# A change to a kernel

A Trainium2 kernel in raw Bass. Each change is traced through the code before it is run; then its result is given, and at the end why.

## The inputs

The reference program's inputs, by name, type and shape:

~~~text
L0_attn_x: float32 [4, 256, 256]
L0_attn_q_kernel: float32 [16, 256, 128]
L0_attn_kv_kernel: float32 [2, 8, 256, 128]
L0_attn_out_kernel: float32 [16, 128, 256]
L0_attn_q_norm_scale: float32 [128]
L0_attn_k_norm_scale: float32 [128]
L0_ffn_w_gate: float32 [256, 1024]
L0_ffn_w_up: float32 [256, 1024]
L0_ffn_w_down: float32 [1024, 256]
L1_attn_W_K: float32 [16, 128, 256]
L1_attn_W_Q: float32 [16, 128, 256]
L1_attn_W_V: float32 [16, 128, 256]
L1_attn_W_O: float32 [256, 2048]
L1_ffn_W1: float32 [1024, 256]
L1_ffn_W2: float32 [256, 1024]
L1_ffn_W3: float32 [1024, 256]
~~~

## The kernel

This version passes the check below. Parts that the changes do not touch are left out, as marked.

~~~python
from contextlib import ExitStack
import concourse.bass as bass
from concourse import mybir
F32 = mybir.dt.float32
F32R = mybir.dt.float32r
BF16 = mybir.dt.bfloat16
U8, U16 = mybir.dt.uint8, mybir.dt.uint16
ALU = mybir.AluOpType
ACT = mybir.ActivationFunctionType
P = 128
D = 256
NC = D // P
TOK = 1024
TILES = TOK // P
DH = 128
PAIRS = 8
UNITS = 8 * PAIRS
# ... lines 18 to 22 left out
HIGH = 3.0e38
MASKED = -1.0e30
WA = (1024, 1536)
# ... lines 26 to 38 stand in the diff
WARM_UP = (11, 2, 3)
HI_HI, HI_LO, LO_HI = (0, 0), (0, 1), (1, 0)
PASSES = (HI_HI, HI_LO, LO_HI)
def live(it, c):
    return it is not None or 0 <= c < UNITS
def need(eng, sem, it, c, per=1):
    if it is not None:
        eng.wait_ge(sem, it * (LOOP_STEP * per) + max(c, 1))
    elif c > 0:
        eng.wait_ge(sem, c)
def need_pairs(eng, sem, it, c, per_pair):
    if it is not None:
        eng.wait_ge(sem, it * (2 * per_pair) + c)
# ... lines 52 to 60 stand in the diff
            return ctx.enter_context(nc.sbuf_tensor(name, shape, dt))
        def sem(name):
            return ctx.enter_context(nc.semaphore(name))
        bank = [ctx.enter_context(nc.psum_tensor(f"bank{i}", [P, 512], F32)) for i in range(8)]
        S_BANK, PJ_BANK, TQ_BANK, PT_BANK, O_BANK, OP_BANK = 0, 2, 4, 5, 6, 7
# ... lines 66 to 69 left out
        a_w = [[sb(f"a_{part}{s}", [P, WA_FFN], F32R) for part in ("hi", "lo")] for s in range(2)]
        b_w = [[sb(f"b_{part}{s}", [P, WB_FFN], F32R) for part in ("hi", "lo")] for s in range(2)]
        with ExitStack() as whole:
# ... lines 73 to 75 left out
            last = sb1("hid_last", [P, 4, 512])
            raw_b = sb1("raw_b", [P, 2, WB_FFN])
# ... lines 78 to 98 left out
        def v_plain(L, slot, t):
            if L == 0:
                return v0[:, slot, t, :]
            return v[:, slot, t // 2 if L == 1 and slot == 0 else t, :]
        enc = [sb("enc_hi", [P, 2, TOK], F32R), sb("enc_lo", [P, 2, TOK], F32R)]
        scores = sb("scores", [P, 2, 384])
        probs = sb("probs", [P, 4, 384])
        probs_t = sb("probs_t", [P, 2, 384])
        blocks = sb("blocks", [P, 2, 384])
        arrived = sb("arrived", [P, 4, 384])
        blank = probs[:, 0, :].bitcast(BF16)
        negmax = sb("negmax", [P, 2, 2])
        rowsum = sb("rowsum", [P, 16, 2])
        rinv = sb("rinv", [P, 16, 2])
# ... lines 113 to 143 left out
        encf = [e[:, :, :].rearrange("p h t -> p (h t)").rearrange("p (j t) -> p j t", j=4) for e in enc]
        w2_a = sb("w2_a", [P, 8, D])
        with ExitStack() as first_layer:
            def sb0(name, shape):
                return first_layer.enter_context(nc.sbuf_tensor(name, shape, F32))
            rot_a = sb0("rot_a", [P, 2, 384])
            rot_b = sb0("rot_b", [P, 2, 384])
            cos_t = sb0("cos_t", [P, 2, 3, DH])
# ... lines 152 to 160 stand in the diff
        w2_b = work[:, 0:8 * D].rearrange("p (a d) -> p a d", d=D)
        s_x = [sem(f"x_loaded{i}") for i in range(5)]
        s_ident, s_rope, s_mask = sem("identity_loaded"), sem("rotation_loaded"), sem("masks_loaded")
        s_scl, s_w2 = sem("scales_loaded"), sem("w2_loaded")
        s_zero, s_half, s_scq = (sem(n) for n in ("zero_set", "half_set", "qscale_made"))
        s_sin, s_cos, s_second = (sem(n) for n in ("sin_made", "cos_made", "second_head_tables"))
        ln = {n: sem("ln_" + n) for n in ("stats", "mv", "ve", "r", "xn", "turned", "hi", "lo")}
        names = ("scores", "max", "exp", "rinv", "pt", "ptev", "pv", "ehi", "elo", "op", "opadd0", "opadd",
                 "proj", "vproj", "qkev", "vev", "sq", "ms", "rp", "rot", "radd", "roped", "tq", "tqev",
                 "a0hi", "a0", "ahi", "a", "bhi", "b", "ptlo", "vlo", "qklo", "tqlo")
        at = [{n: sem(f"L{L}_{n}") for n in names} for L in range(2)]
        raw_as = [[sem(f"L{L}_raw_a{s}") for s in range(2)] for L in range(2)]
        raw_bs = [[sem(f"L{L}_raw_b{s}") for s in range(2)] for L in range(2)]
        fnames = ("whi", "w", "gate", "up", "silu", "h", "abs", "cmp", "hs", "hi", "lo", "whi2", "w2", "down", "xadd")
        ff = [{n: sem(f"F{f}_{n}") for n in fnames} for f in range(2)]
        s_late, s_late_hi, s_late_lo = (sem("late_columns_" + n) for n in ("loaded", "high", "low"))
# ... lines 177 to 185 stand in the diff
            first = [("a9", 1, c, c) for c in range(0, main, 512)]
            ps = first + late[1] if f == 0 else late[0] + late[1] + first
            if f == 1:
                ps += [(f"b{s}", s, c, c) for s in range(2) for c in (0, 512)]
            return ps
        pieces = [ffn_pieces(f) for f in range(2)]
        POOL_PIECES = 2
        def pieces_until(f, last):
            return max(i + 1 for i, p in enumerate(pieces[f]) if p[0] == last)
        def need_pieces(eng, f, last):
            n = pieces_until(f, last)
            if f == 0 and n > POOL_PIECES:
                eng.wait_ge(ff[0]["w2"], n - POOL_PIECES)
            else:
                eng.wait_ge(ff[f]["w"], n)
# ... lines 201 to 205 left out
        def ln_dve_ve(dve, st, t):
            dve.wait_ge(ln["mv"], 8 * st + t + 1)
            nc.vector.tensor_scalar(ln_ve[:, t:t + 1], ln_mv[:, t, 1:2], LN_EPS, None, ALU.add).then_inc(ln["ve"], 1)
# ... lines 209 to 229 left out
        def ln_dve_scale(dve, st, t):
            i = 8 * st + t
            dve.wait_ge(ln["r"], i + 1)
            if i >= 4:
                dve.wait_ge(ln["turned"], i - 3)
            nc.vector.tensor_scalar(xn[:, t % 4, :], x[:, t, :], ln_mv[:, t, 0:1], ln_r[:, t:t + 1],
                                    ALU.subtract, ALU.mult).then_inc(ln["xn"], 1)
        def ln_pe(pe, st, t, bk):
            i = 8 * st + t
            pe.wait_ge(ln["xn"], i + 1)
            for c in range(NC):
                mm = pe.transpose(bank[bk][:, c * P:(c + 1) * P], xn[:, t % 4, c * P:(c + 1) * P], ident)
            mm.then_inc(ln["turned"], 1)
        def ln_act(act, st, t, bk):
            i = 8 * st + t
            act.wait_ge(ln["turned"], i + 1)
            src = bank[bk][:, 0:D].rearrange("p (c t) -> p c t", c=NC)
            nc.scalar.copy(xT[0][:, :, t * P:(t + 1) * P], src).then_inc(ln["hi"], 1)
        def ln_dve_lo(dve, st, t, bk):
            i = 8 * st + t
            dve.wait_ge(ln["hi"], i + 1)
            src = bank[bk][:, 0:D].rearrange("p (c t) -> p c t", c=NC)
            nc.vector.tensor_tensor(xT[1][:, :, t * P:(t + 1) * P], src, xT[0][:, :, t * P:(t + 1) * P].bitcast(F32),
# ... lines 253 to 259 stand in the diff
        def pe_scores(pe, L, it, c):
            s = at[L]
            if live(it, c):
                u = c % 8
                b, hh = u // 2, u % 2
                need(pe, s["max"], it, 2 * c - 2, 2)
                lo = it is not None or c >= SPLIT_SCORES
                if L == 0:
                    need(pe, s["tqev"], it, c - hh + 2)
                    if lo:
                        need(pe, s["tqlo"], it, c - hh + 2 - SPLIT_SCORES)
                    q, k = hh, 2
                else:
                    need(pe, s["qkev"], it, c - u + 4 * (b // 2) + 2 * hh + 2)
# ... lines 274 to 276 left out
                ps, ts = bank[S_BANK + c % 2], slice(b * P, (b + 1) * P)
                pe.matmul(ps[:, 0:128], qk1[:, 0, q, ts], qk1[:, 0, k, ts], start=True, stop=True)
                if lo:
                    for i, (l, r) in enumerate(PASSES):
# ... lines 281 to 284 left out
                        mm = pe.matmul(ps[:, 128:384], lhs, rhs, start=i == 0, stop=i == 2)
                else:
                    mm = pe.matmul(ps[:, 128:384], qk1[:, 1, q, ts], qk1[:, :, k, ts], start=True, stop=True)
                mm.then_inc(s["scores"], 1)
        def pe_output(pe, L, it, c):
            s = at[L]
            m = c - 6
            if live(it, m):
                t, slot = m % 8, (m // 8) % 2
                need(pe, s["elo"], it, m - t % 2 + 2)
                if t == 0:
                    need_pairs(pe, s["b"], it, 4 * (m // 8 + 1), 4)
                if m == SECOND_OUTPUT_FROM:
# ... lines 298 to 305 stand in the diff
                        pe.wait_ge(s["vlo"], UNITS // 2)
                    else:
                        pe.wait_ge(s["tqlo"], UNITS - SPLIT_SCORES)
# ... lines 309 to 330 stand in the diff
        def pe_values(pe, L, it, c):
            s = at[L]
            m = c - 3
            if live(it, m):
# ... lines 335 to 354 stand in the diff
            if L == 0:
                m = c + 3
                if live(it, m):
# ... lines 358 to 361 left out
                    for j in range(3):
                        mm = pe.transpose(bank[TQ_BANK][:, j * P:(j + 1) * P], rot_a[:, m % 2, j * P:(j + 1) * P], ident)
                    mm.then_inc(s["tq"], 1)
# ... lines 365 to 367 left out
        def pe_slot(pe, L, it, c):
# ... lines 369 to 379 left out
            if live(it, m):
                t, slot = m % 8, (m // 8) % 2
                if t == 0:
# ... lines 383 to 385 left out
                    else:
                        need_pairs(pe, s["a"], it, 4 * (m // 8), 4)
                if it is None and m < 8 and (L == 1 or m >= 2):
                    ready = m + 1 if L == 0 else 4 * (m // 4 + 1)
                    pe.wait_ge(ln["lo"], 16 * L + ready)
# ... lines 391 to 398 stand in the diff
                    for i, (g, (l, r)) in enumerate(order):
                        if it is None and m < 2 and g == 0:
                            if (l, r) == HI_HI:
                                pe.wait_ge(s["a0hi"], 1)
                            elif (l, r) == HI_LO:
                                pe.wait_ge(s["a0"], 1)
                            elif m == 0:
                                pe_warm_up(pe, WARM_UP[2])
                            pe.wait_ge(ln["lo" if l else "hi"], m + 1)
                        mm = pe.matmul(ps[:, :], xT[l][:, g, t * P:(t + 1) * P], a_w[slot][r][:, g * 512:(g + 1) * 512],
                                       start=i == 0, stop=i == 5)
                else:
# ... lines 411 to 414 left out
                    for i, (g, (l, r)) in enumerate([(g, p) for g in range(NC) for p in PASSES]):
                        mm = pe.matmul(ps[:, :], a_w[slot][l][:, g * 768 + w * P:g * 768 + (w + 1) * P],
                                       xT[r][:, g, half * 512:(half + 1) * 512], start=i == 0, stop=i == 5)
                mm.then_inc(s["proj"], 1)
# ... lines 419 to 423 left out
            if L == 1:
                m = c + 5
                if live(it, m):
                    t, slot = m % 8, (m // 8) % 2
                    if it is None and m < 8:
                        pe.wait_ge(ln["lo"], 16 + 4 * (m // 4 + 1))
                    need(pe, s["vev"], it, m - 1)
                    need_pairs(pe, s["vlo"], it, m // 2, 4)
                    for i, (g, (l, r)) in enumerate([(g, p) for g in range(NC) for p in PASSES]):
                        mm = pe.matmul(v_bank(m)[:, 0:D], xT[l][:, g, t * P:(t + 1) * P],
                                       a_w[slot][r][:, g * 768 + 512:(g + 1) * 768], start=i == 0, stop=i == 5)
                    mm.then_inc(s["vproj"], 1)
            pe_turn_probs(pe, L, it, c)
            pe_values(pe, L, it, c)
# ... lines 438 to 470 stand in the diff
                u = m % 8
                b, hh = u // 2, u % 2
                need(act, s["pv"], it, m + 1)
                need(act, s["op"], it, m - hh - 6)
                nc.scalar.copy(enc[0][:, hh, b * D:(b + 1) * D], bank[O_BANK][:, 0:D]).then_inc(s["ehi"], 1)
        def act_slot(act, L, it, c):
            s = at[L]
# ... lines 478 to 486 stand in the diff
                need(act, s["proj"], it, m + 1)
                if L == 0:
                    need(act, s["ms"], it, m - 1)
                    for a in range(3):
# ... lines 491 to 498 stand in the diff
                    need(act, s["scores"], it, m - t + 4 * half - 4)
                    if it is None and m == 0:
                        act.wait_ge(ff[0]["down"], 8)
                    src = bank[PJ_BANK + m % 2][:, :].rearrange("p (b s d) -> p s b d", b=2, s=2)
                    dst = qk1[:, :, w, half * D:(half + 1) * D].rearrange("p s (b d) -> p s b d", b=2)
                    if it is None and m < SPLIT_SCORES:
                        nc.scalar.copy(dst, src).then_inc(s["qkev"], 1)
                    else:
                        nc.scalar.copy(dst[:, 0, :, :], src[:, 0, :, :])
                        if w % 2 == 0:
                            hi = q_part(0, w // 2)[:, half * D:(half + 1) * D].rearrange("p (b d) -> p b d", b=2)
                            nc.scalar.copy(hi, src[:, 1, :, :]).then_inc(s["qkev"], 1)
                        else:
                            nc.scalar.copy(k_part(0, w // 2, half), bank[PJ_BANK + m % 2][:, :]).then_inc(s["qkev"], 1)
# ... lines 513 to 516 left out
                    need(act, s["pv"], it, m - t % 2 - 14)
                    if it is None and m == 0:
                        act.wait_ge(ff[0]["cmp"], 12)
                    elif it is None and m == 8:
# ... lines 521 to 530 stand in the diff
                if live(it, m):
                    t = m % 8
                    need(act, s["tq"], it, m + 1)
                    need(act, s["scores"], it, m - t % 2 - 6)
                    src = bank[TQ_BANK][:, 0:384].rearrange("p (a t) -> p a t", a=3)
                    ts, odd = slice(t // 2 * P, (t // 2 + 1) * P), t % 2
                    if it is None and m < SPLIT_SCORES:
                        nc.scalar.copy(qk1[:, odd, 0:3, ts], src).then_inc(s["tqev"], 1)
                    else:
                        nc.scalar.copy(k0_parts[:, 0, t * P:(t + 1) * P], src[:, 2, :])
                        if odd:
                            nc.scalar.copy(q_parts[:, 0:2, ts], src[:, 0:2, :]).then_inc(s["tqev"], 1)
                        else:
                            nc.scalar.copy(qk1[:, 0, 0:3, ts], src).then_inc(s["tqev"], 1)
            if L == 0 and it is None and UNITS - 2 <= c < UNITS:
                act_late_hi(act, c - UNITS + 2)
            if c >= TAIL_SLOT:
                act_turned(act, L, it, c - 2)
                if L == 0:
# ... lines 550 to 558 stand in the diff
                                         bias=negmax[:, c % 2, r:r + 1], scale=-1.0,
# ... lines 560 to 579 stand in the diff
            s, m = at[L], c - 4
            if live(it, m):
                w = m % 8
                need(dve, s["ehi"], it, m + 1)
                dst = slice((w // 2) * D, (w // 2 + 1) * D)
                nc.vector.tensor_tensor(enc[1][:, w % 2, dst], bank[O_BANK][:, 0:D], enc[0][:, w % 2, dst].bitcast(F32),
                                        ALU.subtract).then_inc(s["elo"], 1)
        def dve_turned_lo(dve, L, it, m):
# ... lines 588 to 602 stand in the diff
                need(dve, s["scores"], it, c + 1)
                need(dve, s["exp"], it, 2 * c - 2, 2)
                if L == 0:
                    need(dve, s["rp"], it, c - c % 2 + 2)
        def dve_maxima(dve, L, it, c):
            s = at[L]
            if live(it, c):
                b, hh = c % 8 // 2, c % 2
                for r, (c0, c1) in enumerate(((0, 128), (128, 384))):
                    scale = rms_r[:, 2 * b + r, hh:hh + 1] if L == 0 else -float(DH) ** -0.5
# ... lines 613 to 615 left out
        def dve_heads_lo(dve, L, it, c):
            s, m = at[L], c + 2
            if L == 0 and (it is not None or SPLIT_SCORES <= m < UNITS):
                t = m % 8
                ts = slice(t // 2 * P, (t // 2 + 1) * P)
                need(dve, s["tqev"], it, m + 1)
                if t % 2:
                    nc.vector.tensor_tensor(q_parts[:, 2:4, ts], bank[TQ_BANK][:, 0:D].rearrange("p (a t) -> p a t", a=2),
                                            q_parts[:, 0:2, ts].bitcast(F32), ALU.subtract)
                nc.vector.tensor_tensor(k0_parts[:, 1, t * P:(t + 1) * P], bank[TQ_BANK][:, 256:384],
                                        k0_parts[:, 0, t * P:(t + 1) * P].bitcast(F32), ALU.subtract).then_inc(s["tqlo"], 1)
        def dve_slot(dve, L, it, c):
            s = at[L]
            if c < TAIL_SLOT:
                dve_residual(dve, L, it, c, 0)
# ... lines 631 to 636 stand in the diff
                dve_heads_lo(dve, L, it, c)
            else:
                if c < UNITS:
                    if L == 0 and c > TAIL_SLOT:
                        dve_enc_lo(dve, L, it, c)
                    dve_residual(dve, L, it, c, 0)
                    if L == 1 or c == TAIL_SLOT:
                        dve_enc_lo(dve, L, it, c)
# ... lines 645 to 651 left out
            if live(it, m):
                t = m % 8
                if L == 1 and (it is not None or m >= SPLIT_SCORES):
                    need(dve, s["qkev"], it, m + 1)
                    half, w = t // 4, t % 4
                    if w % 2 == 0:
                        cs = slice(half * D, (half + 1) * D)
                        parts = [q_part(i, w // 2)[:, cs].rearrange("p (b d) -> p b d", b=2) for i in range(2)]
                        src = bank[PJ_BANK + m % 2][:, :].rearrange("p (b s d) -> p s b d", b=2, s=2)[:, 1, :, :]
                    else:
                        parts = [k_part(i, w // 2, half) for i in range(2)]
                        src = bank[PJ_BANK + m % 2][:, :]
# ... lines 664 to 671 stand in the diff
                    need(dve, s["tq"], it, m - 1)
                    nc.vector.tensor_tensor(rot_a[:, m % 2, :], ps[:, 0:384],
                                            cos_t[:, t % 2, :, :].rearrange("p a d -> p (a d)"), ALU.mult)
                    if it is None and m < FIRST_MEANS:
                        dve.wait_ge(s["sq"], 3 * m + 3)
                        nc.vector.tensor_tensor(meansq[:, m % 2, :], sumsq[:, m % 2, :], rms_eps[:, :], ALU.add).then_inc(s["ms"], 1)
                    need(dve, s["radd"], it, m - 1)
                    nc.vector.tensor_tensor(
# ... lines 680 to 690 stand in the diff
            nc.gpsimd.tensor_tensor(lo, src, hi.bitcast(F32), ALU.subtract).then_inc(s_lo, 1)
        def pool_slot(pool, L, it, c):
            s = at[L]
            if L == 0:
                m = c + 3
                if live(it, m):
                    t = m % 8
                    if it is not None or m >= FIRST_MEANS:
                        need(pool, s["sq"], it, 3 * m + 3, 3)
                        nc.gpsimd.tensor_tensor(meansq[:, m % 2, :], sumsq[:, m % 2, :], rms_eps[:, :], ALU.add).then_inc(s["ms"], 1)
# ... lines 701 to 704 left out
                    nc.gpsimd.tensor_tensor(rot_a[:, m % 2, :], rot_a[:, m % 2, :], rot_b[:, m % 2, :],
                                            ALU.add).then_inc(s["radd"], 1)
                    need(pool, s["radd"], it, m + 1)
                    need(pool, s["rp"], it, m + 1)
                    nc.gpsimd.tensor_tensor(rot_a[:, m % 2, 256:384], rot_a[:, m % 2, 256:384],
                                            rms_r[:, t, 2:3].broadcast_to([P, DH]), ALU.mult).then_inc(s["roped"], 1)
            m = c + 5
            second = L == 1 and it is None and -2 <= c < 2
            if second or (it is not None or 8 <= m < 64) and m % 2 == 0:
                pair, part = (1, c + 2) if second else (m // 8 + 1, m % 8 // 2)
                w, slot = WA[L] // 4, pair % 2
# ... lines 716 to 730 left out
            if c in FIRST_B if first else (it is not None or -8 <= m < 56) and m % 2 == 0:
                pair, part = (0, FIRST_B.index(c) + 1) if first else (m // 8 + 1, m % 8 // 2)
                pool_b(pool, L, it, pair, part)
        def pool_b(pool, L, it, pair, part):
            s = at[L]
            w, slot = WB // 4, pair % 2
# ... lines 737 to 753 left out
        def pe_gate_up(pe, f, k, tiles=range(4)):
# ... lines 755 to 757 left out
            for j in tiles:
# ... lines 759 to 778 left out
                elif i == 0:
                    pe.wait_ge(L["max"], 2 * UNITS)
                    if f == 1:
                        pe.wait_ge(s_hadev, 4)
# ... lines 783 to 789 stand in the diff
                for up in range(2):
                    ps = bank[2 * r + up]
                    for q, (g, (l, rr)) in enumerate([(g, p) for g in range(NC) for p in PASSES]):
                        c0 = g * HID + up * 512 + j * P
                        mm = pe.matmul(ps[:, :], a_w[t][l][:, c0:c0 + P], xT[rr][:, g, th * 512:(th + 1) * 512],
                                       start=q == 0, stop=q == 5)
                    mm.then_inc(s["up" if up else "gate"], 1)
                turns = (((), (4,), (5,), (6,), (7,)) if f == 0 else ((4,), (5, 6), (7,), ()))
                if i < len(turns):
                    for tile in turns[i]:
                        if tile == 4:
                            pe.wait_ge(L["elo"], UNITS)
                        elif tile == 5:
                            pe.wait_ge(L["opadd"], UNITS)
# ... lines 804 to 806 left out
        def pe_gate_up_part(pe, half):
            s, cs = ff[0], slice(half * D, (half + 1) * D)
            pe.wait_ge(ln["lo"], 8 + 2 * (half + 1))
            for up in range(2):
                for q, (g, (l, rr)) in enumerate([(g, p) for g in range(NC) for p in PASSES]):
                    c0 = g * HID + up * 512
                    mm = pe.matmul(bank[up][:, cs], a_w[0][l][:, c0:c0 + P], xT[rr][:, g, cs], start=q == 0, stop=q == 5)
# ... lines 814 to 838 left out
        def pe_down(pe, f, k, tiles=range(4)):
            s, L = ff[f], at[f]
            t = k % 2
            for tt in tiles:
# ... lines 843 to 857 left out
                if f == 0:
                    for j in range(4):
                        mm = pe.matmul(bank[6 + d % 2][:, 0:D], hidden(0, k, j)[:, tt * P:(tt + 1) * P],
# ... lines 861 to 868 left out
        def pe_last_down0(pe, tt):
# ... lines 870 to 872 left out
            for j in range(4):
                if tt == 0:
                    pe.wait_ge(ff[0]["hs"], 12 + j + 1)
                mm = pe.matmul(down_bank(0, 12 + tt)[:, 0:D], hidden(0, 3, j)[:, tt * P:(tt + 1) * P],
                               raw_b[:, 1, j * D:(j + 1) * D], start=j == 0, stop=j == 3)
            mm.then_inc(ff[0]["down"], 1)
        def pe_last_down1(pe):
# ... lines 880 to 882 left out
            for j in range(4):
                pe.wait_ge(s["hi"], 12 + j + 1)
                pe.wait_ge(s["lo"], 12 + j + 1)
                for tt in range(4):
                    for q, (l, r) in enumerate(PASSES):
                        mm = pe.matmul(down_bank(1, 12 + tt)[:, 0:D], encf[l][:, j, tt * P:(tt + 1) * P],
# ... lines 889 to 939 left out
        def act_drain0(act):
            for t in range(4):
                act_slot(act, 0, None, UNITS + t)
# ... lines 943 to 948 stand in the diff
                    act_late_hi(act, 3)
            act_piece_hi(act, 0, 0)
# ... lines 951 to 959 left out
        def act_hi(act, k, tiles=range(4)):
# ... lines 961 to 964 left out
            for j in tiles:
                act.wait_ge(ff[1]["h"], 4 * k + j + 1)
                nc.scalar.copy(encf[0][:, j, :], hid[:, k % 2, j, :]).then_inc(ff[1]["hi"], 1)
# ... lines 968 to 1263 left out
        def pool_head(c):
# ... lines 1265 to 1270 left out
            if 3 <= c <= 8:
                n = c - 3
                src, dst = ((w2_a, w2_b), (w2_b, w2_a))[n // 2 % 2]
# ... lines 1274 to 1284 left out
        def _(sp):
# ... lines 1286 to 1296 left out
            def load_a(L, it, pair, part):
                s, slot = at[L], pair % 2
                if part == 0:
                    if L == 1 and it is None and pair == 1:
                        need_pieces(sp, 0, "a9")
                    if it is None and pair == 2:
                        sp.wait_ge(s["a0"], 1 if L == 0 else 4)
                    else:
                        need_pairs(sp, s["a"], it, 4 * (pair - 2), 4)
                n = pair if it is None else it * 2 + pair
                w = WA[L] // A_PARTS[L]
                cs = slice(part * w, (part + 1) * w)
                sp.dma_start(raw_a[:, slot, cs], wa[L][n][:, cs]).then_inc(raw_as[L][slot], 16)
            def load_b(L, it, pair):
                s, slot = at[L], pair % 2
                n = pair if it is None else it * 2 + pair
                if L == 1 and it is None and pair < 2:
                    sp.wait_ge(ff[0]["down"], 12 + 4 * pair)
                need_pairs(sp, s["b"], it, 4 * (pair - 1), 4)
                sp.dma_start(raw_b[:, slot, 0:WB], wb[L][n]).then_inc(raw_bs[L][slot], 16)
            def load_late(L):
                late = (WA_FFN - WA[L]) // 512
# ... lines 1319 to 1356 stand in the diff
            for pair in range(2):
                load_b(1, None, pair)
            sp.wait_ge(ff[0]["down"], 16)
# ... lines 1360 to 1366 stand in the diff
            sp.dma_start(o_v[:, 0:4, :], x[:, 0:4, :]).then_inc(s_out, 16)
            for t in range(4, 8):
                sp.wait_ge(ff[1]["xadd"], 8 + t + 1)
                sp.dma_start(o_v[:, t, :], x[:, t, :]).then_inc(s_out, 16)
            sp.wait_ge(s_out, 5 * 16)
        @block.gpsimd
        def _(pool):
            nc.gpsimd.memset(zero[:, :], 0.0).then_inc(s_zero, 1)
            nc.gpsimd.memset(neg_half[:, :], -0.5).then_inc(s_half, 1)
            nc.gpsimd.memset(rms_eps[:, :], RMS_EPS).then_inc(s_half, 1)
            pool.wait_ge(s_zero, 1)
# ... lines 1378 to 1400 left out
        QA = WA[0] // 4
        @block.scalar
        def _(act):
# ... lines 1404 to 1410 stand in the diff
                ln_act(act, 0, t, 4 + t)
            for L in range(2):
                def head(c):
                    if L == 0 and c == -4:
                        act.wait_ge(s_cos, 2)
                        nc.scalar.copy(cos_t[:, :, 1, :], cos_t[:, :, 0, :]).then_inc(s_second, 1)
                        act.wait_ge(s_sin, 2)
                        nc.scalar.copy(sin_t[:, :, 1, :], sin_t[:, :, 0, :]).then_inc(s_second, 1)
# ... lines 1419 to 1421 left out
                    if L == 0 and -2 <= c < 2:
# ... lines 1423 to 1425 left out
                        nc.scalar.copy(a_w[1][0][:, cs], raw_a[:, 1, cs]).then_inc(at[0]["ahi"], 1)
# ... lines 1427 to 1628 left out
    w2t = a["L1_ffn_W2"].T.reshape(8, P, D).transpose(1, 0, 2).reshape(P, -1)
# ... lines 1630 to 1641 left out
    shuffle = nc.dram_tensor("shuffle", (4, 3, P, P), F32, kind="Internal").ap()
# ... lines 1643 to 1646 left out
~~~

## The check

Each version is built for the chip and then run in the instruction-level simulator with its race detector on. The run must end, and the outputs must be finite and agree with the reference within bounds. A version can fail by a data race, a semaphore race, a deadlock, NaN or inf, wrong values, a read of memory that it has not written, or a refusal by the build. The simulator fills memory that was never written with NaN and refuses most reads of bytes that still belong to an earlier tile. The race detector takes semaphore waits and drains, with what follows from them, as order. Queue order serves between TensorE's matmuls and transposes, except in the row-tile case below; on another engine it does not order a compute instruction's write after an earlier compute instruction's read, whatever the distance. It also counts as data races, when nothing orders them, two engines on one PSUM bank and 32-partition quadrant, reads included; two matmuls from different row tiles of one tiling mode into one bank and quadrant; and two Pool instructions in which different Q7 cores both read or both write the same 16 partitions, the cores being counted from each operand's start partition. A wait on an engine's compute instruction covers its earlier compute instructions. Most reads of SBUF or PSUM bytes last written under another tensor's name are refused, padding included.

## Change 1, to the kernel above

~~~diff
--- before.py
+++ after.py
@@ -26,13 +26,14 @@
 WA_FFN = 2048
 WB = 512
 WB_FFN = 1024
-FIRST_SLOT, LOOP_FROM, LOOP_STEP, LOOPS, LAST_SLOT = -5, (11, 9), 16, 3, 70
+FIRST_SLOT, LOOP_FROM, LOOP_STEP, LOOPS, LAST_SLOT = -5, (9, 9), 16, 3, 70
 FIRST_TAIL = UNITS - 8 + 7
 TAIL_SLOT = UNITS - 4
 SECOND_OUTPUT_FROM, SECOND_OUTPUT_TQ = UNITS - 10, UNITS - 6
-FIRST_SPLIT, SPLIT_VALUES = (8, 0), UNITS - 8
+LAST_OUTPUT_PT = UNITS - 14
+SPLIT_VALUES = UNITS - 8
 SPLIT_SCORES = 8
-MOVED = UNITS - 7
+MOVED = (UNITS - 8, UNITS - 7)
 A_PARTS = (1, 4)
 FIRST_MEANS = LOOP_FROM[0] + 3
 FIRST_B = (1, 2, 4)
@@ -52,9 +53,11 @@
     elif c > 0:
         eng.wait_ge(sem, c)
 def moved(L, it, m):
-    return L == 1 and (it is not None or m < MOVED)
+    return it is not None or m < MOVED[L]
+def normalized(L, it, m):
+    return L == 0 and moved(L, it, m)
 def in_parts(L, it, m):
-    return it is not None or FIRST_SPLIT[L] <= m < SPLIT_VALUES
+    return L == 1 and (it is not None or m < SPLIT_VALUES)
 def build(nc, x_in, wa, wax, wb, wdown0, w2t, consts, scales, shuffle, out):
     with ExitStack() as ctx:
         def sb(name, shape, dt=F32):
@@ -152,9 +155,7 @@
             sin_t = sb0("sin_t", [P, 2, 3, DH])
         v_early = sb("v_early", [P, 2, 2, 512], F32R)
         turned = [turned0, sb("turned1", [P, 2, 2, 256], F32R)]
-        def v_part(L, part, slot, e):
-            if L == 0:
-                return b_w[slot][part][:, WB + e * DH:WB + (e + 1) * DH]
+        def v_part(part, slot, e):
             if e < 2:
                 return v_early[:, slot, part, e * D:(e + 1) * D]
             return b_w[slot][part][:, WB + (e - 2) * D:WB + (e - 1) * D]
@@ -177,9 +178,10 @@
         s_bf, s_hadmm, s_hadev = (sem(n) for n in ("butterfly", "had_product", "w2_made"))
         s_blank, s_had = sem("blank_set"), sem("hadamard_loaded")
         s_out = sem("stored")
-        s_blocks = sem("L1_blocks")
-        s_sent = [sem(f"L1_blocks_sent{i}") for i in range(2)]
-        s_arrived = [sem(f"L1_turned_arrived{i}") for i in range(2)]
+        s_norm, s_scaled = sem("L0_norms"), sem("L0_probs_scaled")
+        s_blocks = [sem(f"L{L}_blocks") for L in range(2)]
+        s_sent = [[sem(f"L{L}_blocks_sent{i}") for i in range(2)] for L in range(2)]
+        s_arrived = [[sem(f"L{L}_turned_arrived{i}") for i in range(2)] for L in range(2)]
         def ffn_pieces(f):
             rest, main = WA_FFN - WA[f], WA[f]
             late = [[(f"x{s}", s, main + c, c) for c in range(0, rest, 512)] for s in range(2)]
@@ -253,7 +255,9 @@
                                     ALU.subtract).then_inc(ln["lo"], 1)
         def v_bank(m):
             return bank[(TQ_BANK, PT_BANK)[m % 2]]
-        def output_bank(m):
+        def output_bank(L, m):
+            if L == 0 and m <= LAST_OUTPUT_PT and m % 2 == 0:
+                return bank[PT_BANK]
             if m < SECOND_OUTPUT_FROM or m % 2:
                 return bank[OP_BANK]
             return bank[TQ_BANK if m >= SECOND_OUTPUT_TQ else PJ_BANK]
@@ -298,8 +302,6 @@
                     pe.wait_ge(s["rot" if L == 0 else "qkev"], UNITS - 1)
                     if L == 1:
                         pe.wait_ge(s["qklo"], UNITS - 1 - SPLIT_SCORES)
-                    if L == 0:
-                        pe.wait_ge(s["vlo"], (UNITS - FIRST_SPLIT[0]) // 2)
                 elif m == SECOND_OUTPUT_TQ:
                     pe.wait_ge(s["tqev" if L == 0 else "vev"], UNITS)
                     if L == 1:
@@ -309,22 +311,25 @@
                 elif m > SECOND_OUTPUT_FROM:
                     pe.wait_ge(s["opadd"], m - 1)
                 else:
-                    need(pe, s["opadd"], it, m)
+                    need(pe, s["opadd"], it, m - 1 if L == 0 and m <= LAST_OUTPUT_PT + 1 else m)
+                one = normalized(L, it, m)
                 for h in range(2):
                     for i, (l, r) in enumerate(PASSES):
-                        mm = pe.matmul(output_bank(m)[:, h * D:(h + 1) * D], enc[l][:, h, t * P:(t + 1) * P],
-                                       b_w[slot][r][:, h * D:(h + 1) * D], start=i == 0, stop=i == 2)
+                        cols = slice(0, D) if one else slice(h * D, (h + 1) * D)
+                        mm = pe.matmul(output_bank(L, m)[:, cols], enc[l][:, h, t * P:(t + 1) * P],
+                                       b_w[slot][r][:, h * D:(h + 1) * D], start=i == 0 and not (one and h),
+                                       stop=i == 2 and not (one and h == 0))
                 mm.then_inc(s["op"], 1)
         def pe_turn_probs(pe, L, it, c):
             s = at[L]
             m = c - 2
             if live(it, m) and not moved(L, it, m):
-                if L == 1 and m == MOVED:
+                if L == 1 and m == MOVED[1]:
                     pe.wait_ge(s["vev"], UNITS)
+                elif L == 0 and m == MOVED[0]:
+                    pe.wait_ge(s["opadd"], LAST_OUTPUT_PT + 1)
                 need(pe, s["exp"], it, 2 * m + 2, 2)
-                need(pe, s["ptev"], it, m)
-                if L == 0 and (it is not None or m > FIRST_SPLIT[L]):
-                    need(pe, s["ptlo"], it, (m if it is not None else min(m, SPLIT_VALUES)) - FIRST_SPLIT[L])
+                need(pe, s["ptev"], it, m - (MOVED[0] if L == 0 else 0))
                 for j in range(3):
                     mm = pe.transpose(bank[PT_BANK][:, j * P:(j + 1) * P], probs[:, m % 4, j * P:(j + 1) * P], ident)
                 mm.then_inc(s["pt"], 1)
@@ -335,20 +340,25 @@
                 u = m % 8
                 b, hh = u // 2, u % 2
                 vc = 0 if L == 0 else hh * DH
-                need(pe, s["ptev"], it, m + 1)
+                if normalized(L, it, m):
+                    need_turned(pe, L, it, m)
+                else:
+                    need(pe, s["ptev"], it, m + 1 - (MOVED[0] if L == 0 else 0))
                 need(pe, s["vev"], it, m - hh + 2)
                 need(pe, s["elo"], it, m)
+                there = arrived[:, m % 4, :] if moved(L, it, m) else probs_t[:, m % 2, :]
                 if in_parts(L, it, m):
-                    need(pe, s["ptlo"], it, m + 1 - FIRST_SPLIT[L])
-                    need_pairs(pe, s["vlo"], it, (m - hh + 2 - FIRST_SPLIT[L]) // 2, 4)
+                    need(pe, s["ptlo"], it, m + 1)
+                    need_pairs(pe, s["vlo"], it, (m - hh + 2) // 2, 4)
                     for i, (l, r) in enumerate(PASSES):
-                        pe.matmul(bank[O_BANK][:, 0:256], v_part(L, l, m // 8 % 2, b)[:, vc:vc + DH], turned[L][:, r, m % 2, :],
+                        pe.matmul(bank[O_BANK][:, 0:256], v_part(l, m // 8 % 2, b)[:, vc:vc + DH], turned[L][:, r, m % 2, :],
                                   start=i == 0, stop=False, skip_group_check=True)
                 else:
-                    pe.matmul(bank[O_BANK][:, 0:256], v_plain(L, m // 8 % 2, 2 * b)[:, vc:vc + DH], probs_t[:, m % 2, 0:256],
+                    if L == 1:
+                        there = probs_t[:, m % 2, :]
+                    pe.matmul(bank[O_BANK][:, 0:256], v_plain(L, m // 8 % 2, 2 * b)[:, vc:vc + DH], there[:, 0:256],
                               start=True, stop=False, skip_group_check=True)
-                last = arrived[:, m % 4, 256:384] if L == 1 and in_parts(L, it, m) else probs_t[:, m % 2, 256:384]
-                pe.matmul(bank[O_BANK][:, 128:256], v_plain(L, m // 8 % 2, 2 * b + 1)[:, vc:vc + DH], last,
+                pe.matmul(bank[O_BANK][:, 128:256], v_plain(L, m // 8 % 2, 2 * b + 1)[:, vc:vc + DH], there[:, 256:384],
                           start=False, stop=True, skip_group_check=True).then_inc(s["pv"], 1)
         def pe_turn_heads(pe, L, it, c):
             s = at[L]
@@ -391,8 +401,6 @@
                 ps = bank[PJ_BANK + m % 2]
                 if L == 0:
                     need(pe, s["rot"], it, m - 1)
-                    if m % 2 == 0 and (it is not None or m - 2 >= FIRST_SPLIT[0]):
-                        need_pairs(pe, s["vlo"], it, (m - FIRST_SPLIT[0]) // 2, 4)
                     order = [(g, p) for g in range(NC) for p in PASSES]
                     if it is None and m < 2:
                         order = [(g, p) for p in ((HI_HI, LO_HI, HI_LO) if m == 0 else PASSES) for g in range(NC)]
@@ -438,33 +446,34 @@
             pe_turn_heads(pe, L, it, c)
             if c == TAIL_SLOT - 1:
                 pe_scores(pe, L, it, TAIL_SLOT)
-        def need_turned(eng, it, m):
-            need(eng, s_arrived[m % 2], it, 32 * (m - m % 2 + 2), 32)
-        def need_sent(eng, it, m):
-            need(eng, s_sent[m % 2], it, 8 * (m - m % 2 + 2), 8)
+        def need_turned(eng, L, it, m):
+            need(eng, s_arrived[L][m % 2], it, 32 * (m - m % 2 + 2), 32)
+        def need_sent(eng, L, it, m):
+            need(eng, s_sent[L][m % 2], it, 8 * (m - m % 2 + 2), 8)
         def act_turned(act, L, it, m):
             s = at[L]
-            if live(it, m):
+            if live(it, m) and not normalized(L, it, m):
                 if moved(L, it, m):
-                    need_turned(act, it, m)
+                    need_turned(act, L, it, m)
                     need(act, s["pv"], it, m - 1)
                     if in_parts(L, it, m):
                         nc.scalar.copy(turned[L][:, 0, m % 2, :], arrived[:, m % 4, 0:256]).then_inc(s["ptev"], 1)
                     else:
                         nc.scalar.copy(probs_t[:, m % 2, :], arrived[:, m % 4, :]).then_inc(s["ptev"], 1)
                     return
-                need(act, s["pt"], it, m + 1 - (MOVED if L == 1 else 0))
+                need(act, s["pt"], it, m + 1 - MOVED[L])
                 need(act, s["pv"], it, m - 1)
-                if in_parts(L, it, m):
-                    nc.scalar.copy(turned[L][:, 0, m % 2, :], bank[PT_BANK][:, 0:256])
-                    nc.scalar.copy(probs_t[:, m % 2, 256:384], bank[PT_BANK][:, 256:384]).then_inc(s["ptev"], 1)
-                else:
-                    nc.scalar.copy(probs_t[:, m % 2, :], bank[PT_BANK][:, 0:384]).then_inc(s["ptev"], 1)
-        def act_send_blocks(act, it, c):
-            if live(it, c) and moved(1, it, c):
-                need(act, s_blocks, it, c + 1)
-                act.dma_start(shuffle[c % 4].rearrange("k p i -> p k i"),
-                              blocks[:, c % 2, :].rearrange("p (k i) -> p k i", k=3)).then_inc(s_sent[c % 2], 16)
+                nc.scalar.copy(probs_t[:, m % 2, :], bank[PT_BANK][:, 0:384]).then_inc(s["ptev"], 1)
+        def send_blocks(eng, L, it, c):
+            if live(it, c) and moved(L, it, c):
+                need(eng, s_blocks[L], it, c + 1)
+                eng.dma_start(shuffle[c % 4].rearrange("k p i -> p k i"),
+                              blocks[:, c % 2, :].rearrange("p (k i) -> p k i", k=3)).then_inc(s_sent[L][c % 2], 16)
+        def act_scale(act, it, m):
+            if live(it, m) and moved(0, it, m):
+                need(act, s_norm, it, m + 1)
+                nc.scalar.mul(probs[:, m % 4, 0:128], probs[:, m % 4, 0:128], rinv[:, m % 16, 0:1])
+                nc.scalar.mul(probs[:, m % 4, 128:384], probs[:, m % 4, 128:384], rinv[:, m % 16, 1:2]).then_inc(s_scaled, 1)
         def act_encoded(act, L, it, m):
             s = at[L]
             if live(it, m):
@@ -478,9 +487,11 @@
             if c <= TAIL_SLOT:
                 act_turned(act, L, it, c - 3)
             if L == 1:
-                act_send_blocks(act, it, c - 1)
+                send_blocks(act, 1, it, c - 1)
             if c <= TAIL_SLOT or L == 1:
                 act_encoded(act, L, it, c - 4)
+            if L == 0:
+                act_scale(act, it, c - 1)
             m = c + 4
             if live(it, m):
                 t = m % 8
@@ -491,8 +502,6 @@
                         nc.scalar.activation(gate[:, m % 2, a * DH:(a + 1) * DH], bank[PJ_BANK + m % 2][:, a * DH:(a + 1) * DH], ACT.Square,
                                              scale=float(DH) ** -0.5, accum_out=sumsq[:, m % 2, a:a + 1]).then_inc(s["sq"], 1)
                     need(act, s["pv"], it, m - t % 2 - 14)
-                    if t % 2 == 0 and (it is not None or m >= FIRST_SPLIT[0]):
-                        nc.scalar.copy(v_part(0, 0, m // 8 % 2, t // 2), bank[PJ_BANK + m % 2][:, 384:512])
                     nc.scalar.copy(v0[:, m // 8 % 2, t, :], bank[PJ_BANK + m % 2][:, 384:512]).then_inc(s["vev"], 1)
                 else:
                     half, w = t // 4, t % 4
@@ -521,10 +530,10 @@
                         act.wait_ge(ff[0]["down"], 12)
                     src = v_bank(m)[:, 0:D]
                     if t % 2 == 0 and m // 8 % 2 == 0:
-                        nc.scalar.copy(v_part(1, 0, m // 8 % 2, t // 2), src).then_inc(s["vev"], 1)
+                        nc.scalar.copy(v_part(0, m // 8 % 2, t // 2), src).then_inc(s["vev"], 1)
                     else:
                         if t % 2 == 0:
-                            nc.scalar.copy(v_part(1, 0, m // 8 % 2, t // 2), src)
+                            nc.scalar.copy(v_part(0, m // 8 % 2, t // 2), src)
                         nc.scalar.copy(v_plain(1, m // 8 % 2, t), src).then_inc(s["vev"], 1)
             if L == 0:
                 m = c + 2
@@ -550,9 +559,9 @@
                     act_encoded(act, L, it, c - 3)
             if live(it, c):
                 if moved(L, it, c - 4):
-                    need(act, s_blocks, it, c - 3)
+                    need(act, s_blocks[L], it, c - 3)
                 else:
-                    need(act, s["pt"], it, c - 3 - (MOVED if L == 1 else 0))
+                    need(act, s["pt"], it, c - 3 - MOVED[L])
                 for r, (c0, c1) in enumerate(((0, 128), (128, 384))):
                     need(act, s["max"], it, 2 * c + 1 + r, 2)
                     nc.scalar.activation(probs[:, c % 4, c0:c1], scores[:, c % 2, c0:c1], ACT.Exp,
@@ -560,20 +569,26 @@
                                          accum_out=rowsum[:, c % 16, r:r + 1]).then_inc(s["exp"], 1)
         def dve_rinv(dve, L, it, c):
             s, m = at[L], c - 2
-            if live(it, m) and m % 2 == 0:
+            if live(it, m) and m % 2 == 0 and not normalized(L, it, m):
                 need(dve, s["exp"], it, 2 * m + 4, 2)
                 u = m % 16
                 nc.vector.reciprocal(rinv[:, u:u + 2, :], rowsum[:, u:u + 2, :]).then_inc(s["rinv"], 1)
         def dve_residual(dve, L, it, c, hh):
             s, m = at[L], c - 7
             if live(it, m):
+                if normalized(L, it, m):
+                    if hh == 0:
+                        need(dve, s["op"], it, m + 1)
+                        nc.vector.tensor_tensor(x[:, m % 8, :], output_bank(L, m)[:, 0:D], x[:, m % 8, :],
+                                                ALU.add).then_inc(s["opadd"], 1)
+                    return
                 if hh == 0:
                     need(dve, s["op"], it, m + 1)
-                    need_pairs(dve, s["rinv"], it, m // 2 + 1, 4)
+                    need_pairs(dve, s["rinv"], it, m // 2 + 1 - (MOVED[0] // 2 if L == 0 else 0), 4)
                 else:
-                    need(dve, s["opadd0"], it, m + 1)
+                    need(dve, s["opadd0"], it, m + 1 - (MOVED[0] if L == 0 else 0))
                 u, r = (m - m % 2 + hh) % 16, m % 2
-                nc.vector.scalar_tensor_tensor(out=x[:, m % 8, :], in0=output_bank(m)[:, hh * D:(hh + 1) * D],
+                nc.vector.scalar_tensor_tensor(out=x[:, m % 8, :], in0=output_bank(L, m)[:, hh * D:(hh + 1) * D],
                                                scalar=rinv[:, u, r:r + 1], in1=x[:, m % 8, :], op0=ALU.mult,
                                                op1=ALU.add).then_inc(s["opadd" if hh else "opadd0"], 1)
         def dve_enc_lo(dve, L, it, c):
@@ -588,15 +603,21 @@
             s = at[L]
             if live(it, m) and in_parts(L, it, m):
                 need(dve, s["ptev"], it, m + 1)
-                src = arrived[:, m % 4, 0:256] if L == 1 else bank[PT_BANK][:, 0:256]
-                nc.vector.tensor_tensor(turned[L][:, 1, m % 2, :], src, turned[L][:, 0, m % 2, :].bitcast(F32),
+                nc.vector.tensor_tensor(turned[L][:, 1, m % 2, :], arrived[:, m % 4, 0:256], turned[L][:, 0, m % 2, :].bitcast(F32),
                                         ALU.subtract).then_inc(s["ptlo"], 1)
-        def dve_blocks(dve, it, c):
-            if live(it, c) and moved(1, it, c):
-                need(dve, at[1]["exp"], it, 2 * c + 2, 2)
+        def dve_blocks(dve, L, it, c):
+            if live(it, c) and moved(L, it, c):
+                if L == 0:
+                    need(dve, s_scaled, it, c + 1)
+                else:
+                    need(dve, at[1]["exp"], it, 2 * c + 2, 2)
                 if it is not None or c >= 2:
-                    need_sent(dve, it, c - 2)
-                nc.vector.transpose(blocks[:, c % 2, :], probs[:, c % 4, :]).then_inc(s_blocks, 1)
+                    need_sent(dve, L, it, c - 2)
+                nc.vector.transpose(blocks[:, c % 2, :], probs[:, c % 4, :]).then_inc(s_blocks[L], 1)
+        def dve_norm(dve, it, c):
+            if live(it, c) and moved(0, it, c):
+                need(dve, at[0]["exp"], it, 2 * c + 2, 2)
+                nc.vector.reciprocal(rinv[:, c % 16, :], rowsum[:, c % 16, :]).then_inc(s_norm, 1)
         def dve_scores_wait(dve, L, it, c):
             s = at[L]
             if live(it, c):
@@ -631,6 +652,8 @@
                 dve_rinv(dve, L, it, c)
                 dve_residual(dve, L, it, c, 1)
                 dve_turned_lo(dve, L, it, c - 3)
+                if L == 0:
+                    dve_blocks(dve, 0, it, c - 1)
                 dve_scores_wait(dve, L, it, c)
                 dve_enc_lo(dve, L, it, c)
                 dve_maxima(dve, L, it, c)
@@ -664,8 +687,8 @@
                     nc.vector.tensor_tensor(parts[1], src, parts[0].bitcast(F32), ALU.subtract).then_inc(s["qklo"], 1)
                 if L == 1 and t % 2 == 0:
                     need(dve, s["vev"], it, m + 1)
-                    nc.vector.tensor_tensor(v_part(1, 1, m // 8 % 2, t // 2), v_bank(m)[:, 0:D],
-                                            v_part(1, 0, m // 8 % 2, t // 2).bitcast(F32), ALU.subtract).then_inc(s["vlo"], 1)
+                    nc.vector.tensor_tensor(v_part(1, m // 8 % 2, t // 2), v_bank(m)[:, 0:D],
+                                            v_part(0, m // 8 % 2, t // 2).bitcast(F32), ALU.subtract).then_inc(s["vlo"], 1)
                 if L == 0:
                     ps = bank[PJ_BANK + m % 2]
                     need(dve, s["vev"], it, m + 1)
@@ -680,11 +703,10 @@
                         rot_b[:, m % 2, :].rearrange("p (a h d) -> p a h d", a=3, h=2),
                         ps[:, 0:384].rearrange("p (a h d) -> p a h d", a=3, h=2)[:, :, ::-1, :],
                         sin_t[:, t % 2, :, :].rearrange("p a (h d) -> p a h d", h=2), ALU.mult).then_inc(s["rot"], 1)
-                    if t % 2 == 0 and (it is not None or m >= FIRST_SPLIT[0]):
-                        nc.vector.tensor_tensor(v_part(0, 1, m // 8 % 2, t // 2), ps[:, 384:512],
-                                                v_part(0, 0, m // 8 % 2, t // 2).bitcast(F32), ALU.subtract).then_inc(s["vlo"], 1)
-            if L == 1:
-                dve_blocks(dve, it, c)
+            if L == 0:
+                dve_norm(dve, it, c)
+            else:
+                dve_blocks(dve, 1, it, c)
         def split(hi, lo, src, eng, s_hi, wait, s_lo):
             nc.gpsimd.tensor_tensor(hi, src, zero[:, 0:1].broadcast_to(list(src.shape)), ALU.add).then_inc(s_hi, 1)
             wait()
@@ -783,7 +805,7 @@
                 elif i == 1:
                     pe.wait_ge(L["rot" if f == 0 else "qkev"], UNITS)
                 else:
-                    pe.wait_ge(L["ptev"], UNITS)
+                    pe.wait_ge(L["ptev"], UNITS - (MOVED[0] if f == 0 else 0))
                     pe.wait_ge(ln["lo"], base + 4)
                     if f == 0:
                         pe.wait_ge(L["opadd"], UNITS - 1)
@@ -943,6 +965,7 @@
                 if t == 0:
                     act_late_hi(act, 2)
                 elif t == 2:
+                    act.wait_ge(s_zero, 1)
                     act_function_ahead(act, ACT.Silu)
                 ln_act(act, 1, t, PJ_BANK + t % 2)
                 if t == 1:
@@ -1319,38 +1342,42 @@
                 for h in range(2):
                     sp.dma_start(hid_last[:, late * h:late * (h + 1), :].rearrange("p j t -> p (j t)"),
                                  wax[L][h]).then_inc(s_late, 16)
-            load_a(0, None, 1, 0)
-            load_b(0, None, 1)
-            for pair in range(2, 4):
-                load_a(0, None, pair, 0)
-                load_b(0, None, pair)
-            load_late(0)
-            with sp.Fori(0, 2) as it:
-                for pair in range(4, 6):
-                    load_a(0, it, pair, 0)
-                    load_b(0, it, pair)
-            sp.dma_start(w2_a[:, :, :].rearrange("p a d -> p (a d)"), w2t).then_inc(s_w2, 16)
-            load_a(0, None, 8, 0)
-            load_a(0, None, 9, 0)
-            for h in range(2):
-                sp.wait_ge(at[0]["b"], 28 + 4 * h)
-                sp.dma_start(raw_b[:, h, :], wdown0[h]).then_inc(raw_bs[0][h], 16)
-            def fetch_turned(c):
-                need_sent(sp, None, c)
+            def fetch_turned(L, c):
+                need_sent(sp, L, None, c)
                 if c >= 2:
-                    need_turned(sp, None, c - 2)
-                need(sp, at[1]["pv"], None, c - 3)
+                    need_turned(sp, L, None, c - 2)
+                need(sp, at[L]["pv"], None, c - 3)
                 for b in range(4):
                     rows = slice(32 * b, 32 * (b + 1))
                     sp.dma_start(arrived[rows, c % 4, :].rearrange("j (r i) -> j r i", r=12),
                                  shuffle[c % 4][:, :, rows].rearrange("k (a j) i -> j (k a) i", a=4)
-                                 ).then_inc(s_arrived[c % 2], 16)
+                                 ).then_inc(s_arrived[L][c % 2], 16)
             def sp_slot(c):
-                fetch_turned(c)
+                fetch_turned(1, c)
                 if c % 8 in (4, 5, 6, 7) and c >= 4 and c // 8 + 3 < PAIRS + 2:
                     load_a(1, None, c // 8 + 3, c % 4)
                 if c % 8 == 7 and c < LAST_SLOT and c // 8 + 2 < PAIRS:
                     load_b(1, None, c // 8 + 2)
+            def sp_slot0(c):
+                if c < MOVED[0]:
+                    send_blocks(sp, 0, None, c)
+                if c >= 1:
+                    fetch_turned(0, c - 1)
+                if c % 8 == 4 and c // 8 + 3 < PAIRS + 2:
+                    load_a(0, None, c // 8 + 3, 0)
+                if c % 8 == 7 and c // 8 + 2 < PAIRS:
+                    load_b(0, None, c // 8 + 2)
+            load_a(0, None, 1, 0)
+            load_b(0, None, 1)
+            load_a(0, None, 2, 0)
+            for c in range(MOVED[0] + 1):
+                sp_slot0(c)
+                if c == 20:
+                    load_late(0)
+            sp.dma_start(w2_a[:, :, :].rearrange("p a d -> p (a d)"), w2t).then_inc(s_w2, 16)
+            for h in range(2):
+                sp.wait_ge(at[0]["b"], 28 + 4 * h)
+                sp.dma_start(raw_b[:, h, :], wdown0[h]).then_inc(raw_bs[0][h], 16)
             for pair in range(2):
                 for part in range(A_PARTS[1]):
                     load_a(1, None, pair, part)
@@ -1360,7 +1387,7 @@
             load_late(1)
             for part in range(A_PARTS[1]):
                 load_a(1, None, 2, part)
-            for c in range(MOVED):
+            for c in range(MOVED[1]):
                 sp_slot(c)
             o_v = out.rearrange("(t p) d -> p t d", p=P)
             sp.wait_ge(ff[1]["xadd"], 8)
@@ -1404,7 +1431,6 @@
             act.dma_start(ident, consts[:, 0:128]).then_inc(s_ident, 16)
             act.dma_start(raw_a[:, 0, 0:WA[0]], wa[0][0]).then_inc(raw_as[0][0], 16)
             act.dma_start(cst[:, 256:768], consts[:, 256:768]).then_inc(s_rope, 16)
-            act.wait_ge(s_zero, 1)
             act.wait_ge(raw_as[0][0], 16)
             nc.scalar.copy(a_w[0][0][:, 0:WA[0]], raw_a[:, 0, 0:WA[0]]).then_inc(at[0]["a0hi"], 1)
             for t in range(2):
~~~

### Trace

1. The diff in order.
 - Constants: `LOOP_FROM` becomes (9, 9), so `FIRST_MEANS` is 12. `LAST_OUTPUT_PT` is 50, `MOVED` is (56, 57), `FIRST_SPLIT` goes.
 - `moved` covers both layers, `normalized` is layer 0 with m < 56, `in_parts` is layer 1 only.
 - `v_part` loses L. New semaphores are `s_norm`, `s_scaled`, and per-layer `s_blocks`, `s_sent`, `s_arrived`.
 - `output_bank(L, m)`: layer 0 even m ≤ 50 uses PT_BANK (5).
 - `pe_output`: the `vlo` wait goes, `opadd` is relaxed by one, and the two heads accumulate in one group.
 - `pe_turn_probs`, `pe_values`: layer 0 reads `arrived`; `ptev` is rebased by 56.
 - ACT: `act_scale` is added and the layer 0 v split removed. DVE: `dve_norm`, `dve_blocks` for layer 0, a one-step residual.
 - Gate-up: the `ptev` wait is rebased. SP: `sp_slot0` is unrolled, `load_late(0)` comes at c == 20. ACT: the `s_zero` wait moves from the start to the layer 1 LN.

2. Do the loop forms agree with the unrolled SP? `LOOP_FROM[0]` = 9, step 16, 3 loops covers slots 9 to 56. Inside the loop `it` is given and `live` is true, with c = 9..24. `need` gives it*16*per + c. The largest looped m for `moved` at c: 24 + 32 = 56. Which helpers would see m ≥ 56 while looping? `act_scale` and `dve_blocks` use c-1 ≤ 55; `send_blocks` for layer 0 is on SP with `it` None. `dve_norm(dve, it, c)` uses c itself: if the loop's last slot were 56, m = 56 would be treated as moved. Whether the loop runs c in 9..24 or 8..23 depends on lines left out.

3. That question is testable against the earlier code. Old `LOOP_FROM` was (11, 9) with layer 1 at 9 and `MOVED` 57 = UNITS - 7. `dve_blocks(dve, it, c)` in layer 1 runs at c, inside the loop up to 56, so m < 57 matches 9..56 exactly. With layer 0 now at 9..56, `dve_norm` at c = 56 in the third trip executes with `it` set: it adds one `s_norm` increment for 56 and writes `rinv[:, 56 % 16]`. `act_scale` at slot 57 asks for m = 56 with `it` None and `moved` false, so nothing waits on that count. The extra reciprocal is harmless in value. `normalized` for `dve_rinv` at c = 58, m = 56 rewrites `rinv[:, 8:10]`, same engine: a WAW on slot 8 with DVE order and intervening waits on `exp` ≥ 116. A detector question remains: on DVE it takes semaphore waits and drains as order, not the queue. Slot 58's rinv follows the `exp` ≥ 116 wait, on ACT work that waits on DVE's `max` counts of slot 57. Closed.

4. Layer 0 unit order at c: ACT exp(c) writes `probs[:, c % 4]`; DVE `dve_norm(c)` waits `exp` 2c+2 and writes rinv; ACT slot c+1 `act_scale(c)` waits `s_norm` c+1 and scales in place; its two muls have a same-engine RAW on the exp, covered because DVE waited for the exp and ACT waits for `s_norm`. DVE slot c+1 `dve_blocks(c)` waits `s_scaled` c+1. SP waits `s_blocks` c+1 and sends. Does rinv overlay a reader? `act_scale(c-16)` read slot c%16; the DVE already waited `s_scaled` c at blocks. Closed.

5. Deadlock between ACT and DVE? DVE slot c: `dve_blocks(c-1)` needs `s_scaled` c, made by ACT slot c `act_scale(c-1)` early in the slot, before ACT's exp(c). ACT's `act_scale(c-1)` needs `s_norm` c, made at the end of DVE slot c-1. DVE's slot c-1 norm needs exp(c-1), ACT's end of slot c-1, which needs `max` from DVE slot c-1, earlier there. No cycle.

6. Exp reuse: ACT exp(c) overwrites `probs[c%4]` read by transpose c-4; waits `s_blocks` ≥ c-3. For c = 56..59, `moved(c-4)` holds for c-4 < 56, closed. For c = 60: c-4 = 56, `need pt, 57-56 = 1`. Closed. In the loop at c = 56 m = 52. Fine.

7. `blocks[c%2]` rewrite: `need_sent(0, c-2)` gives `need(eng, sem, it, 8*(m - m%2 + 2), 8)`. For m = 0: 16; m = 2: 32; each parity counts 16 per send, so send 2 gives 32. Correct. Loop: it*128 + 8*(...): 16 units are 8 sends per parity, 128. Correct. Two sends of one parity in flight? Send c follows blocks(c), which waits sent(c-2). Closed.

8. `shuffle` rows shared: send c writes `shuffle[c%4]`, last read by fetch c-4. SP runs send c then fetch c-1 in slot c; fetch c-1 waits `need_turned(c-3)`, thus at slot c-1 fetch c-2 waited arrived(c-4). So before send c, arrived c-4 is complete. Closed. Layer 1's ACT send starts long after; layer 0's last sends and fetches were consumed by PE `need_turned`, and layer 1 blocks follow. Layer 1 `blocks` first write lacks a sent wait for c < 2, but layer 0 sends 54, 55 have been waited by SP, and PE through arrived, and pv, elo. Closed by that chain.

9. `arrived[c%4]`: fetch c waits `pv` ≥ c-3, i.e. PE unit c-4 read. `need_turned(m)`: 32*(m - m%2 + 2): m = 0 gives 64, four DMAs of 16. Correct.

10. Dead cycle over SP? Slot c fetches c-1 with `pv` ≥ c-4. PE values m at slot m+3 need arrived m, from SP slot m+1, which first needs blocks(m+1) from DVE slot m+2, needing exp(m+1) and its scores, PE slot about m+1. Then `dve_residual` of slot m+2 with hh 0 needs op of m-5, PE slot m+1. No cycle. SP loads: `load_a` at c%8 == 4 pair c//8+3 waits `a` ≥ 4*(pair-2); at c = 4, pair 3 needs 4*1: pool conversions of pair 1 come from slots about 3 on or by ACT at c -2..1. Pair 3 conversion is at m = 16, slot 11 onward; loaded from slot 4. For pair 9 c = 52. `load_b` at c = 7 pair 2 waits `b` ≥ 4; pair 1's b parts are m even in -8..., before slot 8. Pair 2's b is needed at output unit 16, slot 22. First load_a(2) waits `a0` ≥ 1 only. `load_b` pairs 2..7 at c = 7..47. Complete.

11. `load_late(0)` at c = 20 writes `hid_last`; before it stood after pairs 2, 3, so no earlier hazard; its consumers are late. The layout overlap lines are left out.

12. PSUM bank 5 in layer 0: even m ≤ 50 outputs. Output m writes bank 5 after `opadd` ≥ m-1, i.e. residual m-2, the last reader of bank 5. Odd m writes bank 7 after opadd m-1: residual m-2 too. For m = 51: needs 50. m = 52: full opadd ≥ 52, bank 7, last used by 51. Loop: at c = 56, m = 50; loop m range 3..18 plus 32 gives 50 as the last, yet `output_bank(L, m)` sees m = 3..18 in the loop; consistent. Odd loop bank 7. Fine. Transposes of m ≥ 56 into bank 5 wait `opadd` ≥ 51 at m = 56. Earlier LN use of bank 4+t (t up to 3?) includes bank 5; LN reads finish before outputs via `ln["lo"]`. Closed.

13. The one-group accumulation: h=0 `start` at i=0, h=1 continues in columns 0:256, stop on the last. Normalised probabilities make the sum of heads legal. Residual reads `[:, 0:D]`, once, with `opadd` one per unit; x WAR same engine: x[m%8] in0/in1 read and write within an instruction; next touches follow waits. `opadd0` rebased 56; `rinv` count from `dve_rinv` at m = 56..62 is 4, needed m//2+1-28 = 1..4. Correct. `need_pairs(..., None)` emits no wait when `it` is None? Its visible body shows only the first branch and lines follow hidden; presumably like `need`.

14. `pe_values` for layer 0 uses F32 `there` and v0, both plain. `in_parts` false. For layer 1 m in 56 (moved, not parts): `there = probs_t`, as before. `act_turned` layer 0 m ≥ 56 waits `pt` ≥ m-55, `ptev` from 1; PE waits m-55. Match. `pe_turn_probs` with `need ptev m-56`. Match. `ptev` total is 8 = UNITS-56, matching gate-up.

15. v0 rewrite: ACT `vev` copy waits `pv` m - t%2 - 14. Unchanged. Removing the PE `vlo` wait: PJ bank reuse still waits `rot` ≥ m-1, the last DVE reader, and `vev`/`sq` by the rot chain. DVE's first rotate waits `vev` m+1. Closed.

16. `s_zero` moves: `act_function_ahead` of Silu presumably reads `zero`. Other early ACT readers of `zero`: the earlier activations that are printed do not name it; some of the head calls sit in lines left out. `neg_half` and `rms_eps` increments come after the `zero` memset on Pool, and a wait on an engine's compute instruction covers its earlier compute instructions; ACT waits `ms`, a Pool or DVE product, before rms. DVE transpose of [128,384] float is 32×32 blocks, as in layer 1. The mul with `rinv[:, u, 0:1]` is a legal [P,1] scale.

17. `FIRST_MEANS` 12: DVE makes `ms` for m < 12, and Pool makes none in slots c+3 ≤ 11, thus c ≤ 8, matching the loop start at 9. First-loop `need(…, max(c,1))` forms hold.

18. Weighing: the riskiest access is `act_scale`'s in-place write of `probs`, closed by `need(act, s_norm, it, m + 1)` and read under `need(dve, s_scaled, it, c + 1)`. What remains open is only in hidden lines, chiefly early `zero` readers. The forecast is a pass.

Verdict before the run: it passes the check (chance of passing: 71 in 100).

### Result

The version passed the check. It also gave the right result on a Trainium2 chip.

## Why change 1 passed

A near version failed with a data race:

~~~text
PsumBankConflict: PSUM bank conflict (core 0): PE WRITE(bank7) and the earlier DVE READ(bank7) both use PSUM bank 7, partitions 0-31, and nothing orders them: the earlier instruction is DVE instruction #125 and engine PE is only synchronized with DVE instructions through #123.
Prior Instruction I-3956 : DVE TensorTensor wait:S[L0_op]>=1 out=[dt.float32@x_set:[[2048, 128], [1, 256]]] in=[dt.float32@bank7_set:[[512, 128], [1, 256]], dt.float32@x_set:[[2048, 128], [1, 256]]] op=AluOpType.add  update:S[L0_opadd]++1
[cut]
~~~

From that version to this one (the hunks that bear on the fault; 2 others are left out):

~~~diff
--- before.py
+++ after.py
@@ -31,4 +31,5 @@
 TAIL_SLOT = UNITS - 4
 SECOND_OUTPUT_FROM, SECOND_OUTPUT_TQ = UNITS - 10, UNITS - 6
+LAST_OUTPUT_PT = UNITS - 14
 SPLIT_VALUES = UNITS - 8
 SPLIT_SCORES = 8
@@ -255,10 +256,10 @@
         def v_bank(m):
             return bank[(TQ_BANK, PT_BANK)[m % 2]]
-        def output_bank(m):
+        def output_bank(L, m):
+            if L == 0 and m <= LAST_OUTPUT_PT and m % 2 == 0:
+                return bank[PT_BANK]
             if m < SECOND_OUTPUT_FROM or m % 2:
                 return bank[OP_BANK]
             return bank[TQ_BANK if m >= SECOND_OUTPUT_TQ else PJ_BANK]
-        def one_output(m):
-            return slice(m % 2 * D, (m % 2 + 1) * D)
         def pe_scores(pe, L, it, c):
             s = at[L]
@@ -311,10 +312,10 @@
                     pe.wait_ge(s["opadd"], m - 1)
                 else:
-                    need(pe, s["opadd"], it, m - 1 if L == 0 else m)
+                    need(pe, s["opadd"], it, m - 1 if L == 0 and m <= LAST_OUTPUT_PT + 1 else m)
                 one = normalized(L, it, m)
                 for h in range(2):
                     for i, (l, r) in enumerate(PASSES):
-                        cols = one_output(m) if one else slice(h * D, (h + 1) * D)
-                        mm = pe.matmul(output_bank(m)[:, cols], enc[l][:, h, t * P:(t + 1) * P],
+                        cols = slice(0, D) if one else slice(h * D, (h + 1) * D)
+                        mm = pe.matmul(output_bank(L, m)[:, cols], enc[l][:, h, t * P:(t + 1) * P],
                                        b_w[slot][r][:, h * D:(h + 1) * D], start=i == 0 and not (one and h),
                                        stop=i == 2 and not (one and h == 0))
@@ -326,4 +327,6 @@
                 if L == 1 and m == MOVED[1]:
                     pe.wait_ge(s["vev"], UNITS)
+                elif L == 0 and m == MOVED[0]:
+                    pe.wait_ge(s["opadd"], LAST_OUTPUT_PT + 1)
                 need(pe, s["exp"], it, 2 * m + 2, 2)
                 need(pe, s["ptev"], it, m - (MOVED[0] if L == 0 else 0))
@@ -577,5 +580,5 @@
                     if hh == 0:
                         need(dve, s["op"], it, m + 1)
-                        nc.vector.tensor_tensor(x[:, m % 8, :], output_bank(m)[:, one_output(m)], x[:, m % 8, :],
+                        nc.vector.tensor_tensor(x[:, m % 8, :], output_bank(L, m)[:, 0:D], x[:, m % 8, :],
                                                 ALU.add).then_inc(s["opadd"], 1)
                     return
~~~

The easiest place to break is the relaxed wait in `pe_output`: for layer 0 up to m = 51, output m needs only `opadd` ≥ m - 1, so residual m - 1 may still be reading on DVE while PE writes output m.

The near version waited `m - 1` too, but put both outputs in `OP_BANK`, splitting them only by columns through `one_output(m)`. Its message shows DVE reading bank 7 after `S[L0_op]>=1` and updating `L0_opadd`, which is residual 0. The PE write is likely output 1, since `need` with a count of 0 emits no wait. The rule, in the check and in the Trainium skill's PSUM page, is per bank and 32-partition quadrant; disjoint columns do not help.

In the passing version `output_bank` sends even m ≤ `LAST_OUTPUT_PT` (50) to `PT_BANK` (5), odd m to bank 7. Output m then reuses the bank of output m - 2, whose residual is exactly what `opadd` ≥ m - 1 covers. Output 52 returns to bank 7 with the full wait of 52. Bank 5's next user, the transpose of unit 56, waits `opadd` ≥ `LAST_OUTPUT_PT + 1` = 51, past residual 50, the last read of bank 5. The chip run was also right.

The trace in hindsight. The forecast was right. Step 12 decided it: bank 5 and bank 7 alternate, `opadd` ≥ m - 1 covers residual m - 2, and unit 56 waits for 51.

Step 10 is false in "pair 1's b parts are m even in -8": `m // 8 + 1` gives pair 0 for m = -8 to -2, and pair 1 for 0 to 6. Its "pool conversions of pair 1 come from slots about 3 on" is also false: m = c + 5 = 8 there, which is pair 2. Step 13 is false in "lines follow hidden": the diff prints `elif c > 0:` with `eng.wait_ge(sem, c)`. Step 1 is false in "the layer 1 LN": `ln_act(act, 1, t, ...)` is LN stage `st` = 1, which feeds layer 0's feed-forward (`pe_gate_up_part` waits for `ln["lo"]` from 8 on), while layer 1's projections wait for counts above 16.

Steps 2, 3, 11 and 16 rested partly on left-out lines. The pass settles the simulator's side of the `rinv` rewrite and the moved `s_zero` wait.

To carry over. When a wait before a PSUM write is relaxed by one unit, check that consecutive units use different banks, not merely different columns, and that the next other user of each bank waits for its last reader.
